# A change to a kernel

A Trainium2 kernel in raw Bass. Each change is traced through the code before it is run; then its result is given, and at the end why.

## The inputs

From the reference program:

~~~python
kernel_name = 'mk_decoder_preln_d1_seqx_r4_973a48'
~~~

The reference program's inputs, by name, type and shape:

~~~text
x: float32 [8, 512, 256]
ctx_1024: float32 [8, 512, 256]
L0_attn_W_in: float32 [768, 256]
L0_attn_W_out: float32 [256, 256]
L0_attn_f_w1: float32 [2, 64, 1]
L0_attn_f_b1: float32 [2, 64]
L0_attn_f_w2: float32 [2, 256, 64]
L0_attn_f_b2: float32 [2, 256]
L0_xattn_ifgate_w: float32 [16, 768]
L0_xattn_ifgate_b: float32 [16]
L0_xattn_outnorm_w: float32 [256]
L0_ffn_W1: float32 [1024, 256]
L0_ffn_b1: float32 [1024]
L0_ffn_W2: float32 [256, 1024]
L0_ffn_b2: float32 [256]
~~~

## The kernel

This version passes the check below. Parts that the changes do not touch are left out, as marked.

~~~python
from contextlib import ExitStack
import numpy as np
from concourse.bass import ds
from concourse import mybir
F32 = mybir.dt.float32
F32R = mybir.dt.float32r
BF16 = mybir.dt.bfloat16
ALU = mybir.AluOpType
ACT = mybir.ActivationFunctionType
AX_X = mybir.AxisListType.X
P = 128
B, L, D = 8, 512, 256
NT = L // P
KT = D // P
TILES = B * NT
PB = 2
STEPS = B // PB
NC = PB * D
HALF = L // 2
ORDER, HID = 2, 64
NFFT = 2 * L
FJ = 4
LN_EPS = 1e-5
NH, DH = 8, 32
BH = B * NH
CAP = 15.0
DEN_EPS, RMS_EPS = 5e-5, 1e-6
V1 = DH + 1
NPART = 3
NEG = -1e30
FF = 1024
FT = FF // P
Q_EPS = 1e-5
ROUND = 1.5 * 2.0**23
# ... lines 35 to 57 left out
def attention_tables():
    s, t = np.arange(P)[:, None], np.arange(P)[None, :]
    mask = np.tile(np.where(s <= t, 0.0, NEG), (1, NT)).astype(np.float32)
    chunk = np.zeros((NPART, NT, NH, NT, P), np.float32)
    for c in range(NT):
        chunk[:, c, :, c, :] = 1.0
    return mask, chunk.reshape(NPART * NT, NH * NT * P)
def tables():
    fwd, inv, filt, fsum = transform_tables()
    mask, chunk = attention_tables()
    time = np.ascontiguousarray(np.linspace(0.0, 1.0, L, dtype=np.float32).reshape(NT, P).T)
    head = np.arange(P)[:, None] // DH == np.arange(NH // KT * V1)[None, :] // V1
    heads = (head / np.sqrt(DH)).astype(np.float32)
    return {"fwd": fwd, "inv": inv, "filt": filt, "fsum": fsum, "time": time, "mask": mask, "chunk": chunk,
            "heads": heads}
class Count:
    def __init__(self, eng, sem):
        self.eng, self.sem, self.base, self.n = eng, sem, 0, 0
    def from_(self, base):
        self.base, self.n = base, 0
    def then(self, ins):
        self.n += 1
        ins.then_inc(self.sem, 1)
        self.eng.wait_ge(self.sem, self.base + self.n)
def rsqrt_newton(own, dve, out, v, y0, t):
    own.then(dve.tensor_tensor(t, y0, y0, ALU.mult))
    own.then(dve.tensor_tensor(t, t, v, ALU.mult))
    own.then(dve.tensor_scalar(t, t, -0.5, 1.5, ALU.mult, ALU.add))
    own.then(dve.tensor_tensor(out, y0, t, ALU.mult))
def decoder_layer(nc, x, ctx, w_in, w_out, f_w1, f_b1, f_w2, f_b2, ifw, ifb, onw, w1, b1, w2, b2,
                  c_fwd, c_inv, c_filt, c_fsum, c_time, c_mask, c_chunk, c_heads, out):
    NS = 2 * FJ + 1
    FC = NS * P
    HV = NH * V1
    GV = HV // KT
    PAIRS = (NT - 1) * NT // 2
    NEN = PAIRS + (NT - 1) + NT
    main = ExitStack()
    with main:
        def put(stack, name, shape, dt=F32):
            return stack.enter_context(nc.sbuf_tensor(name, shape, dt))
        def sem(name):
            return main.enter_context(nc.semaphore(name))
        def sb(name, shape, dt=F32):
            return put(main, name, shape, dt)
        bank = [main.enter_context(nc.psum_tensor(f"bank{i}", [P, 512], F32)) for i in range(8)]
        scr_q = nc.dram_tensor("scr_q", [B, P, KT * L], F32, kind="Internal").ap()
        scr_k = nc.dram_tensor("scr_k", [B, P, KT * L], F32, kind="Internal").ap()
        scr_a = nc.dram_tensor("scr_a", [NPART, NT, BH, P], BF16, kind="Internal").ap()
        scr_m = nc.dram_tensor("scr_m", [NPART, BH, L], BF16, kind="Internal").ap()
        res = sb("res", [P, TILES, D])
        ident = sb("ident", [P, P])
        mv = sb("mv", [P, TILES, 2])
        stats = sb("stats", [P, TILES, 6])
        rstd = sb("rstd", [P, TILES])
        var_eps = sb("var_eps", [P, TILES])
        lnv = sb("lnv", [P, TILES])
        y0 = sb("y0", [P, TILES])
        nwt = sb("nwt", [P, TILES])
# ... lines 117 to 123 left out
        gain = sb("gain", [P, D])
# ... lines 125 to 164 left out
        pb = ExitStack()
        ctx_s = put(pb, "ctx_s", [P, 2, NT, D])
# ... lines 167 to 170 left out
        heads = put(pb, "heads", [P, GV])
        en = put(pb, "en", [P, NEN, BH])
# ... lines 173 to 191 left out
        cv = put(pb, "cv", [P, 2, NT, NH, V1])
        edec = put(pb, "edec", [P, 2, L])
        pmat = put(pb, "pmat", [P, 2, L])
        vs = put(pb, "vs", [P, PAIRS, NH, V1])
        bd = put(pb, "bd", [P, KT, NT - 1, GV])
        inter = put(pb, "inter", [P, NT - 1, NH, V1])
        num = put(pb, "num", [P, NT, NH, V1])
        sq = put(pb, "sq", [P, NT, NH, DH])
        hout = put(pb, "hout", [P, NT, NH, DH])
        tiny = put(pb, "tiny", [P, 8, NT, NH])
# ... lines 202 to 222 left out
        s_var = sem("s_var")
        s_y0 = sem("s_y0")
        s_lnv = sem("s_lnv")
        s_qabs = sem("s_qabs")
        s_quant = sem("s_quant")
        s_rstd = sem("s_rstd")
# ... lines 229 to 254 left out
        s_lnv2 = sem("s_lnv2")
        s_y02 = sem("s_y02")
        s_var2 = sem("s_var2")
# ... lines 258 to 286 left out
        s_bl = [sem(f"s_bl{u}") for u in range(2)]
        s_cv = sem("s_cv")
        s_vs = sem("s_vs")
        s_sp = sem("s_sp")
        s_bd = sem("s_bd")
        s_ip = sem("s_ip")
        s_in = sem("s_in")
        s_sc = sem("s_sc")
        s_ed = sem("s_ed")
        s_pm = sem("s_pm")
        s_pv = sem("s_pv")
        s_n0 = sem("s_n0")
        s_num = sem("s_num")
        s_sqr = sem("s_sqr")
        s_vh = sem("s_vh")
        s_lh = sem("s_lh")
        s_yh = sem("s_yh")
        s_ra = sem("s_ra")
        s_st3 = sem("s_st3")
        own_b = sem("own_b")
        s_oned = sem("s_oned")
        s_var3 = sem("s_var3")
        s_lnv3 = sem("s_lnv3")
        s_y03 = sem("s_y03")
# ... lines 311 to 324 left out
        N_LDF, N_LDW, N_LDQ = 8, 3, 5
        WIN_JOBS, FS_COLS = 3, [(0, 512), (512, 1024), (1024, FC)]
        J_WOUT = WIN_JOBS
        J_GATE = J_WOUT + 1
        J_F2 = J_GATE + 1
        J_FS = J_F2 + 1
        J_H = J_FS + len(FS_COLS)
        J_SUM = J_H + NS
        J_W1 = J_SUM + 1
        J_W2 = J_W1 + FT // 2
        JOBS = J_W2 + FT // 2
        def copies(job):
            return job + 1 - (job >= J_SUM)
# ... lines 338 to 368 left out
            def load_ctx(b, u, signal):
                sp.dma_start(ctx_s[:, u], ctx[ds(b, 1)].rearrange("a (t p) d -> p (a t) d", p=P)).then_inc(signal, 16)
            def store_qk(b, u):
                sp.dma_start(scr_q[ds(b, 1)].rearrange("a p (k t) -> p (a k) t", k=KT), q_t[:, u]).then_inc(s_sq[u], 16)
                sp.dma_start(scr_k[ds(b, 1)].rearrange("a p (k t) -> p (a k) t", k=KT), k_t[:, u]).then_inc(s_sq[u], 16)
# ... lines 374 to 393 left out
            def load_batch(b, u):
                load_ctx(b, u, s_bl[u])
                sp.dma_start(q_t[:, u], scr_q[ds(b, 1)].rearrange("a p (k t) -> p (a k) t", k=KT)).then_inc(s_bl[u], 16)
                sp.dma_start(k_t[:, u], scr_k[ds(b, 1)].rearrange("a p (k t) -> p (a k) t", k=KT)).then_inc(s_bl[u], 16)
                sp.dma_start(a_st[0:NPART * NT, u], scr_a.rearrange("i c h s -> (i c) h s")[:, ds(b * NH, NH)]).then_inc(s_bl[u], 16)
                sp.dma_start(m_mv[NPART * NT:NPART * NT + NPART, u], scr_m[:, ds(b * NH, NH)]).then_inc(s_bl[u], 16)
# ... lines 400 to 412 left out
        def _(pool):
# ... lines 414 to 423 left out
            with pool.Fori(0, STEPS) as it:
                for g in range(ORDER * FJ):
# ... lines 426 to 429 left out
                    pool.tensor_tensor(spec[:, g % 2, 0], m[:, 0], m[:, 1], ALU.subtract)
                    pool.tensor_tensor(spec[:, g % 2, 1], m[:, 2], m[:, 3], ALU.add).then_inc(s_y, 1)
            pool.wait_ge(s_st2, STEPS)
            pool.memset(onesrow[:], 1.0).then_inc(s_one, 1)
            pool.memset(a_st[:], 1.0).then_inc(s_one, 1)
            pool.dma_start(mask[:], c_mask).then_inc(s_ldm, 16)
            for u in range(2):
                pool.dma_start(m_mv[0:NPART * NT, u], c_chunk.rearrange("r (h t) -> r h t", h=NH)).then_inc(s_ldm, 16)
            pool.wait_ge(s_scr, 16 * 2 * NPART)
            pool.wait_ge(s_en, 2)
            pool.memset(cv[:, :, :, :, DH:V1], 1.0).then_inc(s_oned, 1)
            with pool.Fori(0, B // 2) as it:
                for u in range(2):
                    b = it * 2 + u
                    pool.wait_ge(s_cv, b + 1)
                    pool.wait_ge(s_sp, 1 + it * 4 + 2 * u)
                    for c in range(NT - 1):
                        i0 = c * (c + 1) // 2
                        w = en[:, i0:i0 + c + 1, ds(b * NH, NH)].unsqueeze(3).to_broadcast([P, c + 1, NH, V1])
                        last = pool.tensor_tensor(vs[:, i0:i0 + c + 1], cv[:, u, 0:c + 1], w, ALU.mult)
                    last.then_inc(s_vs, 1)
            pool.wait_ge(s_st3, B)
            with pool.Fori(0, B // 2) as it:
                for u in range(2):
                    pool.wait_ge(s_ob, 1 + it * 4)
                    pool.tensor_tensor(rb[:, u], res[:, ds(it * (2 * NT) + u * NT, NT)],
                                       b2_bc[:].unsqueeze(1).to_broadcast([P, NT, D]), ALU.add).then_inc(s_rb, 1)
        @block.scalar
        def _(act):
# ... lines 459 to 462 left out
            act.wait_ge(s_var, 1)
            act.activation(lnv[:], var_eps[:], ACT.Ln).then_inc(s_lnv, 1)
            act.wait_ge(s_lnv, 1)
            act.activation(y0[:], lnv[:], ACT.Exp, scale=-0.5).then_inc(s_y0, 1)
            def copy_out(job, dst, src):
                act.wait_ge(s_prep, job + 1)
                act.activation(dst, src, ACT.Copy).then_inc(s_prepc, 1)
            for i in range(WIN_JOBS):
                copy_out(i, win_t[:, :, 2 * P * i:2 * P * (i + 1)], bank[i][:].rearrange("p (k n) -> p k n", k=KT))
# ... lines 472 to 475 left out
            act.activation(f2_z[0:HID, 0], bank[J_F2 % 8][0:HID, 0:D], ACT.Copy)
            act.activation(f2_z[HID:P, 1], bank[J_F2 % 8][HID:P, 0:D], ACT.Copy).then_inc(s_prepc, 1)
            for i, (c0, c1) in enumerate(FS_COLS):
                copy_out(J_FS + i, fs_t[:, c0:c1], bank[(J_FS + i) % 8][:, 0:c1 - c0])
# ... lines 480 to 488 left out
            with act.Fori(0, STEPS) as it:
# ... lines 490 to 504 left out
                for q in range(4):
                    act.wait_ge(s_hp, 1 + it * 4 + q + 1)
                    act.wait_ge(s_v2, 1 + it * 4)
                    act.activation(g2_t[:, q // KT, q % KT], bank[4 + q][:], ACT.Copy).then_inc(s_g2, 1)
                for nt in range(2):
                    act.wait_ge(s_yu, 1 + it * (ORDER * FJ) + FJ)
                    act.activation(even[:, nt], bank[4 + nt][:], ACT.Copy).then_inc(s_ev1, 1)
                for q in range(4):
                    act.wait_ge(s_yu, 1 + it * (ORDER * FJ) + 2 * FJ)
                    act.wait_ge(s_u, it * 2 + 2)
                    act.activation(even_q[:, q], bank[4 + q][:, 0:HALF], ACT.Copy).then_inc(s_ev2, 1)
            act.wait_ge(s_var2, 1)
            act.activation(lnv[:], var_eps[:], ACT.Ln).then_inc(s_lnv2, 1)
            act.wait_ge(s_lnv2, 1)
            act.activation(y0[:], lnv[:], ACT.Exp, scale=-0.5).then_inc(s_y02, 1)
            act.activation(identb[:], ident[:], ACT.Copy).then_inc(s_idb, 1)
            with act.Fori(0, B // 2) as it:
                for u in range(2):
                    act.wait_ge(s_sq[u], 1 + it * 32)
                    act.wait_ge(s_gg, 1 + it * 2)
                    for q in range(4):
                        act.wait_ge(s_gt, 1 + it * 8 + 4 * u + q + 1)
                        dst = (q_t if q < KT else k_t)[:, u, q % KT]
                        act.activation(dst, bank[4 * u + q][:], ACT.Copy).then_inc(s_gx, 1)
            act.wait_ge(s_bg, 1)
            act.wait_ge(s_rows, 2)
# ... lines 531 to 543 left out
            act.wait_ge(s_ms, 1)
            act.activation(ek[:, PAIRS + NT - 1:NEN].rearrange("h c s -> h (c s)"), msum[:], ACT.Exp, scale=-1.0).then_inc(s_ek, 1)
            for i, (n0, n1) in enumerate(((0, 8), (8, NEN))):
                act.wait_ge(s_ent, i + 1)
                act.activation(en[:, n0:n1], bank[2 + i][:, 0:(n1 - n0) * BH].rearrange("p (n r) -> p n r", r=BH), ACT.Copy).then_inc(s_en, 1)
            act.wait_ge(s_oned, 1)
            act.wait_ge(s_scr, 16 * 2 * NPART)
            with act.Fori(0, B // 2) as it:
                for u in range(2):
                    b = it * 2 + u
                    act.wait_ge(s_bl[u], it * 80 + 80)
                    act.wait_ge(s_pv, 1 + it * (2 * NH))
                    act.wait_ge(s_vs, 1 + it * 2)
                    act.activation(cv[:, u, :, :, 0:DH], ctx_s[:, u].rearrange("p t (h e) -> p t h e", h=NH), ACT.Copy).then_inc(s_cv, 1)
                    for h in range(NH):
                        n = it * (2 * NH) + u * NH + h
                        act.wait_ge(s_sc, n + 1)
                        act.wait_ge(s_pm, 1 + (n - 1 if u * NH + h else n))
                        act.activation(edec[:, h % 2], bank[2 + h % 2][:], ACT.Exp).then_inc(s_ed, 1)
                    act.wait_ge(s_pv, 1 + b * NH + NH)
                    act.wait_ge(s_ra, 1 + b)
                    act.activation(num[:, 0], bank[4][:, 0:HV].rearrange("p (h e) -> p h e", h=NH), ACT.Copy).then_inc(s_n0, 1)
                    act.wait_ge(s_num, 1 + b + 1)
                    act.wait_ge(s_n0, 1 + b + 1)
                    act.activation(sq[:], num[:, :, :, 0:DH], ACT.Square).then_inc(s_sqr, 1)
                    act.wait_ge(s_vh, b + 1)
                    act.activation(tiny[:, 4], tiny[:, 3], ACT.Ln).then_inc(s_lh, 1)
                    act.wait_ge(s_lh, b + 1)
                    act.activation(tiny[:, 5], tiny[:, 4], ACT.Exp, scale=-0.5).then_inc(s_yh, 1)
            act.wait_ge(s_var3, 1)
            act.activation(lnv[:], var_eps[:], ACT.Ln).then_inc(s_lnv3, 1)
            act.wait_ge(s_lnv3, 1)
            act.activation(y0[:], lnv[:], ACT.Exp, scale=-0.5).then_inc(s_y03, 1)
            with act.Fori(0, B // 2) as it:
                def upper(u):
                    for k in range(KT):
                        act.wait_ge(s_xp, 1 + it * 4 + 2 * u + k + 1)
                        act.wait_ge(s_fo, 1 + it * (2 * FT))
                        act.activation(x3h[:, u, k], bank[k][:], ACT.Copy).then_inc(s_xh, 1)
                upper(0)
                for u in range(2):
# ... lines 585 to 592 left out
        def _(pe):
            for s in (s_yu, s_hp, s_x, s_op, s_tp, s_vp, s_gt, s_gg, s_sp, s_pv, s_fo, s_xp):
                pe.sem_inc(s, 1)
            def begin(job):
                if job >= 8:
                    pe.wait_ge(s_prepc, copies(job - 8))
                return bank[job % 8]
# ... lines 600 to 693 left out
                def forward(o, j):
                    g = o * FJ + j
                    if g >= 2:
                        pe.wait_ge(s_xu, tile0 + g - 1)
                    is_even = j < FJ // 2
                    for cs in range(2):
                        pm = cs if is_even else 1 - cs
                        for nt in range(2):
                            last = pe.matmul(bank[2 * (g % 2) + cs][:], fwd[:, nt, j, cs], vf[:, pm, nt],
                                             start=(nt == 0), stop=(nt == 1))
                    last.then_inc(s_x, 1)
                def part(j, cs):
                    return cs if j < FJ // 2 else 1 - cs
                def backward1(j):
                    pe.wait_ge(s_y, 1 + tile0 + j + 1)
                    for cs in range(2):
                        for nt in range(2):
                            last = pe.matmul(bank[4 + 2 * part(j, cs) + nt][:], inv[:, j, cs, nt * P:(nt + 1) * P],
                                             spec[:, j % 2, cs], start=(j == 0), stop=(j == FJ - 1))
                    last.then_inc(s_yu, 1)
                def backward2(j):
                    pe.wait_ge(s_y, 1 + tile0 + FJ + j + 1)
                    for cs in range(2):
                        odd = part(j, cs)
                        for q in range(4):
                            last = pe.matmul(bank[4 + q][:, odd * HALF:(odd + 1) * HALF],
                                             spec[:, j % 2, cs, q * P:(q + 1) * P], inv[:, j, cs],
                                             start=(j == 0 and cs == 0), stop=(j == FJ - 1), skip_group_check=True)
                    last.then_inc(s_yu, 1)
# ... lines 723 to 785 left out
            with pe.Fori(0, B // 2) as it:
                for u in range(2):
                    b = it * 2 + u
                    def scores(h):
                        n = it * (2 * NH) + u * NH + h
                        rows = slice(DH * (h % (P // DH)), DH * (h % (P // DH)) + DH)
                        k = h // (P // DH)
                        pe.wait_ge(s_pm, 1 + (n - 1 if u * NH + h else n))
                        for c in range(NT):
                            t = slice(c * P, (c + 1) * P)
                            pe.matmul(bank[h % 2][:, t], k_t[rows, u, k, t], q_t[rows, u, k, t], start=True, stop=True)
                        pe.matmul(bank[2 + h % 2][:], identb[:], mask[:], start=True, stop=False)
                        pe.matmul(bank[2 + h % 2][:], a_st[:, u, h], m_mv[:, u, h], start=False, stop=True).then_inc(s_sc, 1)
# ... lines 799 to 804 left out
                    for k in range(KT):
# ... lines 806 to 810 left out
                        last.then_inc(s_sp, 1)
                    pe.wait_ge(s_bd, b * 2 + 2)
                    for c in range(1, NT):
                        for k in range(KT):
                            last = pe.matmul(bank[4 + c][:, k * GV:(k + 1) * GV], q_t[:, u, k, c * P:(c + 1) * P], bd[:, k, c - 1],
                                             start=True, stop=True)
                        last.then_inc(s_ip, 1)
                    pe.wait_ge(s_in, b * (NT - 1) + NT - 1)
                    for h in range(NH):
                        pe.wait_ge(s_pm, 1 + it * (2 * NH) + u * NH + h + 1)
                        for c in range(NT):
                            last = pe.matmul(bank[4 + c][:, h * V1:(h + 1) * V1], pmat[:, h % 2, c * P:(c + 1) * P], cv[:, u, c, h],
                                             start=True, stop=True)
                        last.then_inc(s_pv, 1)
                        if h + 2 < NH:
                            scores(h + 2)
            with pe.Fori(0, B // 2) as it:
                def turn(u):
                    pe.wait_ge(s_x3, it * 2 + u + 1)
                    pe.wait_ge(s_xl, 1 + it * 4 + 2 * u)
                    for k in range(KT):
                        for t in range(NT):
                            last = pe.transpose(bank[k][:, t * P:(t + 1) * P], x3[:, u, t, k * P:(k + 1) * P], ident[:])
                        last.then_inc(s_xp, 1)
                def hidden(u, f):
                    n = it * (2 * FT) + u * FT + f
                    pe.wait_ge(s_fr, 1 + (n - 3 if u * FT + f > 2 else it * (2 * FT)))
                    for k in range(KT):
                        for i, part_ in enumerate((x3h, x3l)):
                            last = pe.matmul(bank[2 + f % 4][:], wq1_t[:, k, f * P:(f + 1) * P], part_[:, u, k],
                                             start=(k == 0 and i == 0), stop=(k == KT - 1 and i == 1))
                    last.then_inc(s_fp, 1)
# ... lines 843 to 865 left out
        def _(dve):
# ... lines 867 to 870 left out
            for t in range(NT):
                dve.scalar_tensor_tensor(feat[:, t], fw1_bc[:], time[:, t:t + 1], fb1_bc[:], ALU.mult, ALU.add).then_inc(s_feat, 1)
            dve.wait_ge(s_ldx, 16 * B)
            for i in range(TILES):
# ... lines 875 to 879 left out
            dve.tensor_scalar(var_eps[:], mv[:, :, 1], LN_EPS, None, ALU.add).then_inc(s_var, 1)
# ... lines 881 to 883 left out
            for i, flat in enumerate((w1_flat, w2_flat)):
                dve.tensor_reduce(qsum[:, i:i + 1], flat, AX_X, ALU.add, apply_absolute_value=True).then_inc(s_qabs, 1)
            own.then(dve.tensor_scalar(gain[:], gain[:], 1.0, None, ALU.add))
            dve.wait_ge(s_y0, 1)
            rsqrt_newton(own, dve, rstd[:], var_eps[:], y0[:], nwt[:])
# ... lines 889 to 891 left out
            for i, flat in enumerate((w1_flat, w2_flat)):
                own.then(dve.tensor_scalar(flat, flat, qrec[:, i:i + 1], 1.0, ALU.mult, ALU.min))
                own.then(dve.tensor_scalar(flat, flat, -1.0, ROUND, ALU.max, ALU.add))
                dve.tensor_scalar(flat, flat, -ROUND, None, ALU.add).then_inc(s_quant, 1)
            dve.wait_ge(s_prep, JOBS)
            dve.wait_ge(s_prepc, copies(JOBS - 1))
            own = Count(dve, own_a)
            OWN_A = 2
            with dve.Fori(0, STEPS) as it:
# ... lines 901 to 910 left out
                def products(o, j):
                    g = o * FJ + j
                    tile = it * (ORDER * FJ) + g
                    dve.wait_ge(s_x, 1 + tile + 1)
                    dve.wait_ge(s_y, 1 + (tile - 1 if g else it * (ORDER * FJ)))
                    xc, xs = (bank[2 * (g % 2) + cs][:].rearrange("p (b d) -> p b d", b=PB) for cs in range(2))
                    h = [filt[:, o, n].unsqueeze(1).to_broadcast([P, PB, D]) for n in (j, FJ + j, 2 * FJ if j == 0 else j)]
                    for i, (spectrum, filter_) in enumerate(((xc, h[0]), (xs, h[1]), (xs, h[2]), (xc, h[1]))):
                        last = dve.tensor_tensor(prod[:, g % 2, i].rearrange("p (b d) -> p b d", b=PB), spectrum,
                                                 filter_, ALU.mult)
                    last.then_inc(s_xu, 1)
# ... lines 922 to 948 left out
                for q in range(4):
                    two = ds(it * (PB * NT) + 2 * q, 2)
                    dve.wait_ge(s_op, 1 + it * 4 + q + 1)
                    dve.tensor_tensor(res[:, two], res[:, two], bank[q][:].rearrange("p (t d) -> p t d", t=2),
                                      ALU.add).then_inc(s_res, 1)
                for q in range(4):
                    dve.wait_ge(s_res, 1 + it * 4 + q + 1)
# ... lines 956 to 960 left out
            def token_variances(signal):
                own.then([dve.bn_aggr(mv[:, i], stats[:, i]) for i in range(TILES)][-1])
                dve.tensor_scalar(var_eps[:], mv[:, :, 1], LN_EPS, None, ALU.add).then_inc(signal, 1)
            own = Count(dve, own_n)
            dve.wait_ge(s_st2, STEPS)
            token_variances(s_var2)
            own.then(dve.tensor_tensor(wkv[:], wg_t[:, KT:2 * KT], wg_t[:, 2 * KT:3 * KT], ALU.add))
            dve.wait_ge(s_y02, 1)
            rsqrt_newton(own, dve, rstd[:], var_eps[:], y0[:], nwt[:])
# ... lines 970 to 1001 left out
            own.then(dve.tensor_tensor_scan(mx[:], aw[:], aw[:], -3e38, ALU.max, ALU.max))
            dve.tensor_scalar(nmx[:], mx[:], -1.0, None, ALU.mult).then_inc(s_mx, 1)
            dve.tensor_tensor(msum[:], lf[:], mx[:], ALU.add).then_inc(s_ms, 1)
            dve.wait_ge(s_mx, 1)
            for parts, whole, r in ((ap3, aw, 0), (mp3, nmx, 2)):
# ... lines 1007 to 1012 left out
            OWN_B = 28
# ... lines 1014 to 1016 left out
            with dve.Fori(0, B // 2) as it:
                own.from_(it * OWN_B)
                for u in range(2):
                    b = it * 2 + u
                    row = ds(b * NH, NH)
                    for k in range(KT):
                        dve.wait_ge(s_sp, 1 + b * 2 + k + 1)
                        dve.tensor_tensor(bd[:, k], bank[4 + k][:, 0:(NT - 1) * GV].rearrange("p (c e) -> p c e", c=NT - 1),
                                          heads[:].unsqueeze(1).to_broadcast([P, NT - 1, GV]), ALU.mult).then_inc(s_bd, 1)
                    for c in range(1, NT):
                        dve.wait_ge(s_ip, b * (NT - 1) + c)
                        w = en[:, PAIRS + c - 1, row].unsqueeze(2).to_broadcast([P, NH, V1])
                        dve.tensor_tensor(inter[:, c - 1], bank[4 + c][:, 0:HV].rearrange("p (h e) -> p h e", h=NH), w,
                                          ALU.mult).then_inc(s_in, 1)
                    for h in range(NH):
                        n = it * (2 * NH) + u * NH + h
                        dve.wait_ge(s_ed, n + 1)
                        dve.wait_ge(s_pv, 1 + (n - 1 if u * NH + h else n))
                        dve.scalar_tensor_tensor(pmat[:, h % 2], bank[h % 2][:], float(DH) ** -0.5, edec[:, h % 2], ALU.mult,
                                                 ALU.mult).then_inc(s_pm, 1)
                    dve.wait_ge(s_pv, 1 + b * NH + NH)
                    dve.wait_ge(s_in, b * (NT - 1) + NT - 1)
                    for c in range(1, NT):
                        last = dve.tensor_tensor(num[:, c], bank[4 + c][:, 0:HV].rearrange("p (h e) -> p h e", h=NH),
                                                 inter[:, c - 1], ALU.add)
                    last.then_inc(s_num, 1)
                    dve.wait_ge(s_num, 1 + b + 1)
                    dve.wait_ge(s_n0, 1 + b + 1)
                    total = num[:, :, :, DH]
                    den, rden, ms, v, y, tmp, f = (tiny[:, i] for i in (0, 1, 2, 3, 5, 6, 7))
                    own.then(dve.scalar_tensor_tensor(den, total, -1.0, total, ALU.mult, ALU.max))
                    own.then(dve.tensor_tensor(den, den, en[:, PAIRS + NT - 1:NEN, row], ALU.max))
                    own.then(dve.tensor_scalar(den, den, DEN_EPS, None, ALU.add))
                    own.then(dve.reciprocal(rden, den))
                    dve.wait_ge(s_sqr, b + 1)
                    own.then(dve.tensor_reduce(ms, sq[:], AX_X, ALU.add))
                    own.then(dve.tensor_tensor(ms, ms, rden, ALU.mult))
                    own.then(dve.tensor_tensor(ms, ms, rden, ALU.mult))
                    dve.tensor_scalar(v, ms, 1.0 / DH, RMS_EPS, ALU.mult, ALU.add).then_inc(s_vh, 1)
                    dve.wait_ge(s_yh, b + 1)
                    rsqrt_newton(own, dve, f, v, y, tmp)
                    own.then(dve.tensor_tensor(f, f, rden, ALU.mult))
                    own.then(dve.tensor_tensor(hout[:], num[:, :, :, 0:DH], f.unsqueeze(3).to_broadcast([P, NT, NH, DH]), ALU.mult))
                    flat = hout[:].rearrange("p t h e -> p t (h e)")
                    own.then(dve.tensor_tensor(flat, flat, gain[:].unsqueeze(1).to_broadcast([P, NT, D]), ALU.mult))
                    tiles = ds(it * (2 * NT) + u * NT, NT)
                    dve.tensor_tensor(res[:, tiles], res[:, tiles], flat, ALU.add).then_inc(s_ra, 1)
                    dve.wait_ge(s_ra, 1 + b + 1)
                    for t in range(NT):
                        one = ds(it * (2 * NT) + u * NT + t, 1)
                        last = dve.bn_stats(stats[:, one], res[:, one])
                    last.then_inc(s_st3, 1)
                assert own.n == OWN_B
            own = Count(dve, own_f)
            dve.wait_ge(s_st3, B)
            token_variances(s_var3)
            dve.wait_ge(s_y03, 1)
            rsqrt_newton(own, dve, rstd[:], var_eps[:], y0[:], nwt[:])
            with dve.Fori(0, B // 2) as it:
                def normalise(u):
                    dve.wait_ge(s_xp, 1 + it * 4)
                    for t in range(NT):
                        one = ds(it * (2 * NT) + u * NT + t, 1)
                        last = dve.tensor_scalar(x3[:, u, t:t + 1], res[:, one], mv[:, one, 0], rstd[:, one], ALU.subtract, ALU.mult)
                    last.then_inc(s_x3, 1)
                def lower(u):
                    for k in range(KT):
                        dve.wait_ge(s_xh, it * 4 + 2 * u + k + 1)
                        dve.wait_ge(s_fo, 1 + it * (2 * FT))
                        dve.tensor_tensor(x3l[:, u, k], bank[k][:], x3h[:, u, k].bitcast(F32), ALU.subtract).then_inc(s_xl, 1)
# ... lines 1087 to 1105 left out
_INS = ['x', 'ctx_1024', 'L0_attn_W_in', 'L0_attn_W_out', 'L0_attn_f_w1', 'L0_attn_f_b1', 'L0_attn_f_w2',
        'L0_attn_f_b2', 'L0_xattn_ifgate_w', 'L0_xattn_ifgate_b', 'L0_xattn_outnorm_w', 'L0_ffn_W1', 'L0_ffn_b1',
        'L0_ffn_W2', 'L0_ffn_b2']
def kernel(**inputs):
# ... lines 1110 to 1115 left out
    args = [nc.dram_tensor(name, a.shape, mybir.dt.from_np(a.dtype), kind="ExternalInput").ap()
            for name, a in arrays.items()]
    args.append(nc.dram_tensor("out_0_dram", (B, L, D), F32, kind="ExternalOutput").ap())
# ... lines 1119 to 1122 left out
~~~

## The check

Each version is built for the chip and then run in the instruction-level simulator with its race detector on. The run must end, and the outputs must be finite and agree with the reference within bounds. A version can fail by a data race, a semaphore race, a deadlock, NaN or inf, wrong values, a read of memory that it has not written, or a refusal by the build. The simulator fills memory that was never written with NaN and refuses most reads of bytes that still belong to an earlier tile. The race detector takes semaphore waits and drains, with what follows from them, as order. Queue order serves between TensorE's matmuls and transposes, except in the row-tile case below; on another engine it does not order a compute instruction's write after an earlier compute instruction's read, whatever the distance. It also counts as data races, when nothing orders them, two engines on one PSUM bank and 32-partition quadrant, reads included; two matmuls from different row tiles of one tiling mode into one bank and quadrant; and two Pool instructions in which different Q7 cores both read or both write the same 16 partitions, the cores being counted from each operand's start partition. A wait on an engine's compute instruction covers its earlier compute instructions. Most reads of SBUF or PSUM bytes last written under another tensor's name are refused, padding included.

## Change 1, to the kernel above

~~~diff
--- before.py
+++ after.py
@@ -4,6 +4,7 @@
 from concourse import mybir
 F32 = mybir.dt.float32
 F32R = mybir.dt.float32r
+I32 = mybir.dt.int32
 BF16 = mybir.dt.bfloat16
 ALU = mybir.AluOpType
 ACT = mybir.ActivationFunctionType
@@ -26,6 +27,7 @@
 CAP = 15.0
 DEN_EPS, RMS_EPS = 5e-5, 1e-6
 V1 = DH + 1
+PADH = 2
 NPART = 3
 NEG = -1e30
 FF = 1024
@@ -79,11 +81,12 @@
         self.n += 1
         ins.then_inc(self.sem, 1)
         self.eng.wait_ge(self.sem, self.base + self.n)
-def rsqrt_newton(own, dve, out, v, y0, t):
-    own.then(dve.tensor_tensor(t, y0, y0, ALU.mult))
-    own.then(dve.tensor_tensor(t, t, v, ALU.mult))
-    own.then(dve.tensor_scalar(t, t, -0.5, 1.5, ALU.mult, ALU.add))
-    own.then(dve.tensor_tensor(out, y0, t, ALU.mult))
+def inverse_root(own, dve, y, v, t):
+    own.then(dve.tensor_scalar(y.bitcast(I32), v.bitcast(I32), -0.5, float(0x5F3759DF), ALU.mult, ALU.add))
+    for _ in range(3):
+        own.then(dve.tensor_tensor(t, y, y, ALU.mult))
+        own.then(dve.scalar_tensor_tensor(t, t, -0.5, v, ALU.mult, ALU.mult))
+        own.then(dve.scalar_tensor_tensor(y, t, 1.5, y, ALU.add, ALU.mult))
 def decoder_layer(nc, x, ctx, w_in, w_out, f_w1, f_b1, f_w2, f_b2, ifw, ifb, onw, w1, b1, w2, b2,
                   c_fwd, c_inv, c_filt, c_fsum, c_time, c_mask, c_chunk, c_heads, out):
     NS = 2 * FJ + 1
@@ -111,8 +114,6 @@
         stats = sb("stats", [P, TILES, 6])
         rstd = sb("rstd", [P, TILES])
         var_eps = sb("var_eps", [P, TILES])
-        lnv = sb("lnv", [P, TILES])
-        y0 = sb("y0", [P, TILES])
         nwt = sb("nwt", [P, TILES])
         win_t = sb("win_t", [P, KT, 3 * D])
         wout_t = sb("wout_t", [P, KT, D])
@@ -189,13 +190,13 @@
         rem = put(pg, "rem", [BH, 4, L])
         onesrow = put(pg, "onesrow", [BH, L])
         pg.close()
-        cv = put(pb, "cv", [P, 2, NT, NH, V1])
+        cv = put(pb, "cv", [P, 2, NT, NH + PADH, V1])
         edec = put(pb, "edec", [P, 2, L])
         pmat = put(pb, "pmat", [P, 2, L])
         vs = put(pb, "vs", [P, PAIRS, NH, V1])
         bd = put(pb, "bd", [P, KT, NT - 1, GV])
         inter = put(pb, "inter", [P, NT - 1, NH, V1])
-        num = put(pb, "num", [P, NT, NH, V1])
+        num = put(pb, "num", [P, 2, NT, NH, V1])
         sq = put(pb, "sq", [P, NT, NH, DH])
         hout = put(pb, "hout", [P, NT, NH, DH])
         tiny = put(pb, "tiny", [P, 8, NT, NH])
@@ -220,12 +221,8 @@
         s_silu = sem("s_silu")
         s_prep = sem("s_prep")
         s_prepc = sem("s_prepc")
-        s_var = sem("s_var")
-        s_y0 = sem("s_y0")
-        s_lnv = sem("s_lnv")
         s_qabs = sem("s_qabs")
         s_quant = sem("s_quant")
-        s_rstd = sem("s_rstd")
         own_p = sem("own_p")
         s_xn = sem("s_xn")
         s_tp = sem("s_tp")
@@ -252,9 +249,6 @@
         s_res = sem("s_res")
         s_out = sem("s_out")
         s_st2 = sem("s_st2")
-        s_lnv2 = sem("s_lnv2")
-        s_y02 = sem("s_y02")
-        s_var2 = sem("s_var2")
         own_n = sem("own_n")
         s_cl = [sem(f"s_cl{u}") for u in range(2)]
         s_qn = sem("s_qn")
@@ -298,16 +292,10 @@
         s_n0 = sem("s_n0")
         s_num = sem("s_num")
         s_sqr = sem("s_sqr")
-        s_vh = sem("s_vh")
-        s_lh = sem("s_lh")
-        s_yh = sem("s_yh")
         s_ra = sem("s_ra")
         s_st3 = sem("s_st3")
         own_b = sem("own_b")
         s_oned = sem("s_oned")
-        s_var3 = sem("s_var3")
-        s_lnv3 = sem("s_lnv3")
-        s_y03 = sem("s_y03")
         own_f = sem("own_f")
         own_c = sem("own_c")
         s_x3 = sem("s_x3")
@@ -437,7 +425,8 @@
                 pool.dma_start(m_mv[0:NPART * NT, u], c_chunk.rearrange("r (h t) -> r h t", h=NH)).then_inc(s_ldm, 16)
             pool.wait_ge(s_scr, 16 * 2 * NPART)
             pool.wait_ge(s_en, 2)
-            pool.memset(cv[:, :, :, :, DH:V1], 1.0).then_inc(s_oned, 1)
+            pool.memset(cv[:, :, :, 0:NH, DH:V1], 1.0)
+            pool.memset(cv[:, :, :, NH:NH + PADH], 0.0).then_inc(s_oned, 1)
             with pool.Fori(0, B // 2) as it:
                 for u in range(2):
                     b = it * 2 + u
@@ -446,7 +435,7 @@
                     for c in range(NT - 1):
                         i0 = c * (c + 1) // 2
                         w = en[:, i0:i0 + c + 1, ds(b * NH, NH)].unsqueeze(3).to_broadcast([P, c + 1, NH, V1])
-                        last = pool.tensor_tensor(vs[:, i0:i0 + c + 1], cv[:, u, 0:c + 1], w, ALU.mult)
+                        last = pool.tensor_tensor(vs[:, i0:i0 + c + 1], cv[:, u, 0:c + 1, 0:NH], w, ALU.mult)
                     last.then_inc(s_vs, 1)
             pool.wait_ge(s_st3, B)
             with pool.Fori(0, B // 2) as it:
@@ -460,10 +449,6 @@
                 act.sem_inc(s, 1)
             act.wait_ge(s_feat, NT)
             act.activation(feat[:], feat[:], ACT.Silu).then_inc(s_silu, 1)
-            act.wait_ge(s_var, 1)
-            act.activation(lnv[:], var_eps[:], ACT.Ln).then_inc(s_lnv, 1)
-            act.wait_ge(s_lnv, 1)
-            act.activation(y0[:], lnv[:], ACT.Exp, scale=-0.5).then_inc(s_y0, 1)
             def copy_out(job, dst, src):
                 act.wait_ge(s_prep, job + 1)
                 act.activation(dst, src, ACT.Copy).then_inc(s_prepc, 1)
@@ -513,10 +498,6 @@
                     act.wait_ge(s_yu, 1 + it * (ORDER * FJ) + 2 * FJ)
                     act.wait_ge(s_u, it * 2 + 2)
                     act.activation(even_q[:, q], bank[4 + q][:, 0:HALF], ACT.Copy).then_inc(s_ev2, 1)
-            act.wait_ge(s_var2, 1)
-            act.activation(lnv[:], var_eps[:], ACT.Ln).then_inc(s_lnv2, 1)
-            act.wait_ge(s_lnv2, 1)
-            act.activation(y0[:], lnv[:], ACT.Exp, scale=-0.5).then_inc(s_y02, 1)
             act.activation(identb[:], ident[:], ACT.Copy).then_inc(s_idb, 1)
             with act.Fori(0, B // 2) as it:
                 for u in range(2):
@@ -548,32 +529,34 @@
                 act.activation(en[:, n0:n1], bank[2 + i][:, 0:(n1 - n0) * BH].rearrange("p (n r) -> p n r", r=BH), ACT.Copy).then_inc(s_en, 1)
             act.wait_ge(s_oned, 1)
             act.wait_ge(s_scr, 16 * 2 * NPART)
-            with act.Fori(0, B // 2) as it:
-                for u in range(2):
-                    b = it * 2 + u
-                    act.wait_ge(s_bl[u], it * 80 + 80)
-                    act.wait_ge(s_pv, 1 + it * (2 * NH))
-                    act.wait_ge(s_vs, 1 + it * 2)
-                    act.activation(cv[:, u, :, :, 0:DH], ctx_s[:, u].rearrange("p t (h e) -> p t h e", h=NH), ACT.Copy).then_inc(s_cv, 1)
-                    for h in range(NH):
-                        n = it * (2 * NH) + u * NH + h
-                        act.wait_ge(s_sc, n + 1)
-                        act.wait_ge(s_pm, 1 + (n - 1 if u * NH + h else n))
-                        act.activation(edec[:, h % 2], bank[2 + h % 2][:], ACT.Exp).then_inc(s_ed, 1)
-                    act.wait_ge(s_pv, 1 + b * NH + NH)
-                    act.wait_ge(s_ra, 1 + b)
-                    act.activation(num[:, 0], bank[4][:, 0:HV].rearrange("p (h e) -> p h e", h=NH), ACT.Copy).then_inc(s_n0, 1)
-                    act.wait_ge(s_num, 1 + b + 1)
-                    act.wait_ge(s_n0, 1 + b + 1)
-                    act.activation(sq[:], num[:, :, :, 0:DH], ACT.Square).then_inc(s_sqr, 1)
-                    act.wait_ge(s_vh, b + 1)
-                    act.activation(tiny[:, 4], tiny[:, 3], ACT.Ln).then_inc(s_lh, 1)
-                    act.wait_ge(s_lh, b + 1)
-                    act.activation(tiny[:, 5], tiny[:, 4], ACT.Exp, scale=-0.5).then_inc(s_yh, 1)
-            act.wait_ge(s_var3, 1)
-            act.activation(lnv[:], var_eps[:], ACT.Ln).then_inc(s_lnv3, 1)
-            act.wait_ge(s_lnv3, 1)
-            act.activation(y0[:], lnv[:], ACT.Exp, scale=-0.5).then_inc(s_y03, 1)
+            def values(turn, u):
+                act.wait_ge(s_bl[u], turn * 80 + 80)
+                act.wait_ge(s_pv, 1 + (turn * (2 * NH) + u * NH - (0 if u == 0 else NH)))
+                act.wait_ge(s_vs, 1 + turn * 2)
+                act.activation(cv[:, u, :, 0:NH, 0:DH], ctx_s[:, u].rearrange("p t (h e) -> p t h e", h=NH), ACT.Copy).then_inc(s_cv, 1)
+            def decays(turn, u, more=True):
+                b = turn * 2 + u
+                for h in range(NH):
+                    n = turn * (2 * NH) + u * NH + h
+                    act.wait_ge(s_sc, n + 1)
+                    act.wait_ge(s_pm, 1 + (n - 1 if u * NH + h else n))
+                    act.activation(edec[:, h % 2], bank[2 + h % 2][:], ACT.Exp).then_inc(s_ed, 1)
+                    if h == NH // 2 and more:
+                        values(turn + u, 1 - u)
+                act.wait_ge(s_pv, 1 + b * NH + NH)
+                act.wait_ge(s_ra, 1 + turn * 2)
+                act.activation(num[:, u, 0], bank[4][:, 0:HV].rearrange("p (h e) -> p h e", h=NH), ACT.Copy).then_inc(s_n0, 1)
+                act.wait_ge(s_num, 1 + b + 1)
+                act.wait_ge(s_n0, 1 + b + 1)
+                act.wait_ge(s_ra, 1 + b)
+                act.activation(sq[:], num[:, u, :, :, 0:DH], ACT.Square).then_inc(s_sqr, 1)
+            values(0, 0)
+            with act.Fori(0, B // 2 - 1) as it:
+                decays(it, 0)
+                decays(it, 1)
+            decays(B // 2 - 1, 0)
+            decays(B // 2 - 1, 1, more=False)
+            act.wait_ge(s_st3, B)
             with act.Fori(0, B // 2) as it:
                 def upper(u):
                     for k in range(KT):
@@ -819,8 +802,8 @@
                     for h in range(NH):
                         pe.wait_ge(s_pm, 1 + it * (2 * NH) + u * NH + h + 1)
                         for c in range(NT):
-                            last = pe.matmul(bank[4 + c][:, h * V1:(h + 1) * V1], pmat[:, h % 2, c * P:(c + 1) * P], cv[:, u, c, h],
-                                             start=True, stop=True)
+                            last = pe.matmul(bank[4 + c][:, h * V1:(h + 1 + PADH) * V1], pmat[:, h % 2, c * P:(c + 1) * P],
+                                             cv[:, u, c, h:h + 1 + PADH].rearrange("p h e -> p (h e)"), start=True, stop=True)
                         last.then_inc(s_pv, 1)
                         if h + 2 < NH:
                             scores(h + 2)
@@ -877,15 +860,14 @@
             for i in range(TILES):
                 last = dve.bn_aggr(mv[:, i], stats[:, i])
             own.then(last)
-            dve.tensor_scalar(var_eps[:], mv[:, :, 1], LN_EPS, None, ALU.add).then_inc(s_var, 1)
+            own.then(dve.tensor_scalar(var_eps[:], mv[:, :, 1], LN_EPS, None, ALU.add))
+            inverse_root(own, dve, rstd[:], var_eps[:], nwt[:])
             dve.wait_ge(s_ldq, 16 * N_LDQ)
             w1_flat = w1_nat[:].rearrange("p i c -> p (i c)")
             w2_flat = w2_nat[:].rearrange("p i c -> p (i c)")
             for i, flat in enumerate((w1_flat, w2_flat)):
                 dve.tensor_reduce(qsum[:, i:i + 1], flat, AX_X, ALU.add, apply_absolute_value=True).then_inc(s_qabs, 1)
             own.then(dve.tensor_scalar(gain[:], gain[:], 1.0, None, ALU.add))
-            dve.wait_ge(s_y0, 1)
-            rsqrt_newton(own, dve, rstd[:], var_eps[:], y0[:], nwt[:])
             dve.wait_ge(s_prep, J_SUM + 1)
             own.then(dve.tensor_scalar(qden[:], bank[J_SUM % 8][:, 0:2], 1.0 / (FF * D), Q_EPS, ALU.mult, ALU.add))
             own.then(dve.reciprocal(qrec[:], qden[:]))
@@ -958,15 +940,16 @@
                         last = dve.bn_stats(stats[:, one], res[:, one])
                 last.then_inc(s_st2, 1)
                 assert own.n == OWN_A
-            def token_variances(signal):
-                own.then([dve.bn_aggr(mv[:, i], stats[:, i]) for i in range(TILES)][-1])
-                dve.tensor_scalar(var_eps[:], mv[:, :, 1], LN_EPS, None, ALU.add).then_inc(signal, 1)
+            def token_roots():
+                for i in range(TILES):
+                    last = dve.bn_aggr(mv[:, i], stats[:, i])
+                own.then(last)
+                own.then(dve.tensor_scalar(var_eps[:], mv[:, :, 1], LN_EPS, None, ALU.add))
+                inverse_root(own, dve, rstd[:], var_eps[:], nwt[:])
             own = Count(dve, own_n)
             dve.wait_ge(s_st2, STEPS)
-            token_variances(s_var2)
+            token_roots()
             own.then(dve.tensor_tensor(wkv[:], wg_t[:, KT:2 * KT], wg_t[:, 2 * KT:3 * KT], ALU.add))
-            dve.wait_ge(s_y02, 1)
-            rsqrt_newton(own, dve, rstd[:], var_eps[:], y0[:], nwt[:])
             with dve.Fori(0, B // 2) as it:
                 for u in range(2):
                     dve.wait_ge(s_gt, 1 + it * 8)
@@ -1010,68 +993,80 @@
                 own.then(dve.tensor_tensor(rem[:, r + 1], rem[:, r], parts[:, 1], ALU.subtract))
                 dve.tensor_copy(parts[:, 2], rem[:, r + 1]).then_inc(s_parts, 1)
             own = Count(dve, own_b)
-            OWN_B = 28
+            OWN_B = 21
             dve.wait_ge(s_en, 2)
             dve.wait_ge(s_scr, 16 * 2 * NPART)
             dve.wait_ge(s_lda, 16)
-            with dve.Fori(0, B // 2) as it:
-                own.from_(it * OWN_B)
-                for u in range(2):
-                    b = it * 2 + u
-                    row = ds(b * NH, NH)
-                    for k in range(KT):
-                        dve.wait_ge(s_sp, 1 + b * 2 + k + 1)
-                        dve.tensor_tensor(bd[:, k], bank[4 + k][:, 0:(NT - 1) * GV].rearrange("p (c e) -> p c e", c=NT - 1),
-                                          heads[:].unsqueeze(1).to_broadcast([P, NT - 1, GV]), ALU.mult).then_inc(s_bd, 1)
-                    for c in range(1, NT):
-                        dve.wait_ge(s_ip, b * (NT - 1) + c)
-                        w = en[:, PAIRS + c - 1, row].unsqueeze(2).to_broadcast([P, NH, V1])
-                        dve.tensor_tensor(inter[:, c - 1], bank[4 + c][:, 0:HV].rearrange("p (h e) -> p h e", h=NH), w,
-                                          ALU.mult).then_inc(s_in, 1)
-                    for h in range(NH):
-                        n = it * (2 * NH) + u * NH + h
-                        dve.wait_ge(s_ed, n + 1)
-                        dve.wait_ge(s_pv, 1 + (n - 1 if u * NH + h else n))
-                        dve.scalar_tensor_tensor(pmat[:, h % 2], bank[h % 2][:], float(DH) ** -0.5, edec[:, h % 2], ALU.mult,
-                                                 ALU.mult).then_inc(s_pm, 1)
-                    dve.wait_ge(s_pv, 1 + b * NH + NH)
-                    dve.wait_ge(s_in, b * (NT - 1) + NT - 1)
-                    for c in range(1, NT):
-                        last = dve.tensor_tensor(num[:, c], bank[4 + c][:, 0:HV].rearrange("p (h e) -> p h e", h=NH),
-                                                 inter[:, c - 1], ALU.add)
-                    last.then_inc(s_num, 1)
-                    dve.wait_ge(s_num, 1 + b + 1)
-                    dve.wait_ge(s_n0, 1 + b + 1)
-                    total = num[:, :, :, DH]
-                    den, rden, ms, v, y, tmp, f = (tiny[:, i] for i in (0, 1, 2, 3, 5, 6, 7))
-                    own.then(dve.scalar_tensor_tensor(den, total, -1.0, total, ALU.mult, ALU.max))
-                    own.then(dve.tensor_tensor(den, den, en[:, PAIRS + NT - 1:NEN, row], ALU.max))
-                    own.then(dve.tensor_scalar(den, den, DEN_EPS, None, ALU.add))
-                    own.then(dve.reciprocal(rden, den))
-                    dve.wait_ge(s_sqr, b + 1)
-                    own.then(dve.tensor_reduce(ms, sq[:], AX_X, ALU.add))
-                    own.then(dve.tensor_tensor(ms, ms, rden, ALU.mult))
-                    own.then(dve.tensor_tensor(ms, ms, rden, ALU.mult))
-                    dve.tensor_scalar(v, ms, 1.0 / DH, RMS_EPS, ALU.mult, ALU.add).then_inc(s_vh, 1)
-                    dve.wait_ge(s_yh, b + 1)
-                    rsqrt_newton(own, dve, f, v, y, tmp)
-                    own.then(dve.tensor_tensor(f, f, rden, ALU.mult))
-                    own.then(dve.tensor_tensor(hout[:], num[:, :, :, 0:DH], f.unsqueeze(3).to_broadcast([P, NT, NH, DH]), ALU.mult))
-                    flat = hout[:].rearrange("p t h e -> p t (h e)")
-                    own.then(dve.tensor_tensor(flat, flat, gain[:].unsqueeze(1).to_broadcast([P, NT, D]), ALU.mult))
-                    tiles = ds(it * (2 * NT) + u * NT, NT)
-                    dve.tensor_tensor(res[:, tiles], res[:, tiles], flat, ALU.add).then_inc(s_ra, 1)
-                    dve.wait_ge(s_ra, 1 + b + 1)
-                    for t in range(NT):
-                        one = ds(it * (2 * NT) + u * NT + t, 1)
-                        last = dve.bn_stats(stats[:, one], res[:, one])
-                    last.then_inc(s_st3, 1)
+            def finish(b, u):
+                own.from_(b * OWN_B)
+                row = ds(b * NH, NH)
+                total = num[:, u, :, :, DH]
+                den, rden, ms, v, tmp, f = (tiny[:, i] for i in range(6))
+                flat = hout[:].rearrange("p t h e -> p t (h e)")
+                own.then(dve.scalar_tensor_tensor(den, total, -1.0, total, ALU.mult, ALU.max))
+                own.then(dve.tensor_tensor(den, den, en[:, PAIRS + NT - 1:NEN, row], ALU.max))
+                own.then(dve.tensor_scalar(den, den, DEN_EPS, None, ALU.add))
+                own.then(dve.reciprocal(rden, den))
+                yield
+                dve.wait_ge(s_sqr, b + 1)
+                own.then(dve.tensor_reduce(ms, sq[:], AX_X, ALU.add))
+                yield
+                own.then(dve.tensor_tensor(ms, ms, rden, ALU.mult))
+                own.then(dve.tensor_tensor(ms, ms, rden, ALU.mult))
+                own.then(dve.tensor_scalar(v, ms, 1.0 / DH, RMS_EPS, ALU.mult, ALU.add))
+                inverse_root(own, dve, f, v, tmp)
+                own.then(dve.tensor_tensor(f, f, rden, ALU.mult))
+                yield
+                own.then(dve.tensor_tensor(hout[:], num[:, u, :, :, 0:DH], f.unsqueeze(3).to_broadcast([P, NT, NH, DH]), ALU.mult))
+                yield
+                own.then(dve.tensor_tensor(flat, flat, gain[:].unsqueeze(1).to_broadcast([P, NT, D]), ALU.mult))
+                yield
+                dve.tensor_tensor(res[:, ds(b * NT, NT)], res[:, ds(b * NT, NT)], flat, ALU.add).then_inc(s_ra, 1)
+                yield
+                dve.wait_ge(s_ra, 1 + b + 1)
+                for t in range(NT):
+                    last = dve.bn_stats(stats[:, ds(b * NT + t, 1)], res[:, ds(b * NT + t, 1)])
+                last.then_inc(s_st3, 1)
                 assert own.n == OWN_B
+                yield
+            def batch(turn, u, before):
+                b = turn * 2 + u
+                row = ds(b * NH, NH)
+                steps = iter(before)
+                for k in range(KT):
+                    dve.wait_ge(s_sp, 1 + b * 2 + k + 1)
+                    dve.tensor_tensor(bd[:, k], bank[4 + k][:, 0:(NT - 1) * GV].rearrange("p (c e) -> p c e", c=NT - 1),
+                                      heads[:].unsqueeze(1).to_broadcast([P, NT - 1, GV]), ALU.mult).then_inc(s_bd, 1)
+                for c in range(1, NT):
+                    dve.wait_ge(s_ip, b * (NT - 1) + c)
+                    w = en[:, PAIRS + c - 1, row].unsqueeze(2).to_broadcast([P, NH, V1])
+                    dve.tensor_tensor(inter[:, c - 1], bank[4 + c][:, 0:HV].rearrange("p (h e) -> p h e", h=NH), w,
+                                      ALU.mult).then_inc(s_in, 1)
+                for h in range(NH):
+                    n = turn * (2 * NH) + u * NH + h
+                    dve.wait_ge(s_ed, n + 1)
+                    dve.wait_ge(s_pv, 1 + (n - 1 if u * NH + h else n))
+                    dve.scalar_tensor_tensor(pmat[:, h % 2], bank[h % 2][:], float(DH) ** -0.5, edec[:, h % 2], ALU.mult,
+                                             ALU.mult).then_inc(s_pm, 1)
+                    next(steps, None)
+                dve.wait_ge(s_pv, 1 + b * NH + NH)
+                dve.wait_ge(s_in, b * (NT - 1) + NT - 1)
+                for c in range(1, NT):
+                    last = dve.tensor_tensor(num[:, u, c], bank[4 + c][:, 0:HV].rearrange("p (h e) -> p h e", h=NH),
+                                             inter[:, c - 1], ALU.add)
+                last.then_inc(s_num, 1)
+                dve.wait_ge(s_num, 1 + b + 1)
+                dve.wait_ge(s_n0, 1 + b + 1)
+            batch(0, 0, ())
+            with dve.Fori(0, B // 2 - 1) as it:
+                batch(it, 1, finish(it * 2, 0))
+                batch(it + 1, 0, finish(it * 2 + 1, 1))
+            batch(B // 2 - 1, 1, finish(B - 2, 0))
+            for _ in finish(B - 1, 1):
+                pass
             own = Count(dve, own_f)
             dve.wait_ge(s_st3, B)
-            token_variances(s_var3)
-            dve.wait_ge(s_y03, 1)
-            rsqrt_newton(own, dve, rstd[:], var_eps[:], y0[:], nwt[:])
+            token_roots()
             with dve.Fori(0, B // 2) as it:
                 def normalise(u):
                     dve.wait_ge(s_xp, 1 + it * 4)
~~~

### Trace

1. The diff in order, with no judgement yet.
 - It adds `I32` and `PADH = 2`.
 - `rsqrt_newton` is replaced by `inverse_root`: an integer seed plus three rounds, 1 + 3*3 = 10 counted DVE instructions.
 - `lnv` and `y0` go; `cv` gets 10 head slots per chunk; `num` gets a leading dimension of 2.
 - Semaphores `s_var*`, `s_lnv*`, `s_y0*`, `s_vh`, `s_lh`, `s_yh`, `s_rstd` go.
 - Pool: the ones memset is limited to heads 0:8, a zero memset covers heads 8:10, and the `vs` read is limited to 0:8.
 - ACT: the Ln/Exp pairs go, and the batch loop becomes `values` and `decays`, with `values` called inside `decays` at h == 4.
 - PE: the `pmat` by `cv` matmul covers three heads' columns in banks 4..7.
 - DVE: the prologue roots move, `token_roots` is added, and the batch loop splits into `batch` and a generator `finish`, with `OWN_B = 21`.

2. `inverse_root`. The seed reads `v.bitcast(I32)`, converts it to fp32, multiplies by -0.5, adds 0x5F3759DF and writes int32. fp32 rounding above 2^24 costs low mantissa bits of the seed only, and three Newton rounds absorb that. A round computes t = y*y, then t = -0.5*t*v, then y = (t + 1.5)*y, which is the right recurrence. Every instruction goes through `own.then`, so each read follows a waited write. Both `tensor_scalar` and `scalar_tensor_tensor` act on SBUF tiles. No fault is found here.

3. `rstd` is rewritten in `token_roots`. Could DVE readers from the previous phase still be open? `dve.wait_ge(s_st2, STEPS)` and later `dve.wait_ge(s_st3, B)` wait on later DVE instructions, which cover the earlier ones. Lines 889 to 891 and the gate loop are left out and are not guessed at.

4. `cv` padding. The strides are now 330 floats per chunk and 33 per head. Head h = 7 reads slots 7:10, of which 8 and 9 are zeroed by Pool under the name `cv`. The chain is Pool `s_oned`, then ACT `wait_ge(s_oned, 1)`, then `s_ed`, then DVE `s_pm`, then PE. The first of the two memsets carries no increment, but a wait on a later instruction of the engine covers it. The two write disjoint bytes, and both start at partition 0.

5. PE output columns. Head 0 writes 0:99, head 4 writes 132:231, head 7 writes 231:330, all within the 512 of one bank. Head h's columns are also written by heads h-1 and h-2 with `start=True`, and head h's own matmul comes last. PSUM writes land in issue order on TensorE, as the Trainium skill's PSUM page states, so the final value is right. Head 0 reads slots 1 and 2, which the one `values` activation has filled together with slot 0.

6. DVE `finish`. Counted instructions: 4 + 1 + 3 + 10 + 1 + 1 + 1 = 21, matching `OWN_B`. It has 7 yields, and `batch` calls `next` 8 times, so the assertion and the last `s_st3` are reached. `own.from_(b * OWN_B)` gives 0, 21, 42 and so on, in batch order 0, 1, 2, ..., 7. With the final `finish(B - 1, 1)` all eight batches are finished.

7. Buffers around `finish`. Could ACT overwrite `sq` before `finish(b-1)` reads it? ACT waits `s_ra >= 1 + b`, which follows `finish(b-1)`. For `num[:, u, 0]`, ACT waits `s_ra >= 1 + turn*2`; at turn 1, u = 0 that is 3, so batches 0 and 1 are finished. DVE runs `finish(1)` within batch 2's heads, needing only `s_sqr >= 2`, which ACT gives at the end of `decays(0, 1)`. That closes both the order and the liveness of this pair.

8. The ACT call sequence. `values(0,0)`; turn 0: `decays(0,0)` calls `values(0 + 0, 1)`, and `decays(0,1)` calls `values(0 + 1, 0)`. A middle trip, it = 1, calls `values(1,1)` and `values(2,0)`. The tail calls `values(3,1)` and then nothing. Each batch gets exactly one `values`.

9. Are the waits in `values` satisfiable at these new places? The line is `act.wait_ge(s_pv, 1 + (turn * (2 * NH) + u * NH - (0 if u == 0 else NH)))`. Numbers:
 - `values(0,0)`: 1. PE's initial `sem_inc` meets it.
 - `values(0,1)`: 1 + 0 + 8 - 8 = 1. Met.
 - `values(1,0)`: 1 + 16 + 0 - 0 = 17.
 - `values(1,1)`: 1 + 16 + 8 - 8 = 17.
 PE adds one to `s_pv` per head, eight per batch, on top of the initial 1. So 17 means all eight heads of batches 0 and 1.

10. Where does ACT stand when it asks for 17? It is inside `decays(0,1)`, just after h = 4, n = 12. It has issued 13 increments of `s_ed`; heads 5, 6 and 7 of batch 1 come after `values(1,0)` in its queue. DVE for n = 13 needs `dve.wait_ge(s_ed, n + 1)`, that is 14, and stops at 13. PE for h = 5 of batch 1 needs `s_pm >= 1 + 0 + 8 + 5 + 1 = 15`; DVE has brought `s_pm` to 1 + 13 = 14. PE has therefore finished batch 1's heads 0 to 4, and `s_pv` stands at 1 + 8 + 5 = 14. ACT waits for 17.

11. Could anything else raise `s_pv` or supply `edec`? The unchanged DVE wait `s_pv >= 1 + b * NH + NH` fixes eight increments per batch. `edec` is written only by ACT's Exp. Even one unseen extra count on `s_ed` would let only one more head through, to `s_pv` = 15, still below 17. The cycle is closed: ACT on PE's head 7, PE on DVE's `pmat`, DVE on ACT's `edec`. The last read of `cv[:, 0]` by PE was in batch 0, at `s_pv` = 9, so the wait asks for a whole batch more than that reuse needs.

12. Remaining places. `s_vs >= 3` in `values(1,0)` needs batch 1's `vs`, which needs `s_cv` = 2 and batch 1's `s_sp`, both available. The `s_bl[0] >= 160` wait depends on left-out SP lines. SBUF grows by 2112 + 4224 bytes less 256; the total cannot be formed from the printed lines.

13. Weighing. The roots, the padding, the generator counts and the `num` double buffer all trace clean on the printed lines. The `s_pv` wait of 17 at h = 4 of batch 1 cannot be met on any schedule, and nothing earlier is certain to fail. The forecast is a hang in the cross-attention batch loop during its first trip, with ACT, DVE and PE waiting on each other.

Verdict before the run: it deadlocks (chance of passing: 2 in 100).

### Result

The version deadlocked.

~~~text
DeadlockException: Deadlock detected!
simulate(): machine quiescent with 40 timeline(s) still parked — deadlock:
  core 0 I-1818: parked on SemWait { wait: SyncWait { sync_type: semaphore, id: 179, ant_name: Some("s_pm"), wait_mode: sem_ge_reg, wait_value: None, wait_reg: Some("PE_tmp_1815") }, receive_overhead_ns: 29 }
  core 0 I-3160: parked on SemWait { wait: SyncWait { sync_type: semaphore, id: 178, ant_name: Some("s_ed"), wait_mode: sem_ge_reg, wait_value: None, wait_reg: Some("DVE_tmp_3157") }, receive_overhead_ns: 11 }
  core 0 I-4040: parked on SemWait { wait: SyncWait { sync_type: semaphore, id: 180, ant_name: Some("s_pv"), wait_mode: sem_ge_reg, wait_value: None, wait_reg: Some("SP_tmp_212") }, receive_overhead_ns: 0 }
[cut]
~~~

## Trying a fix

Steps 9 to 11 found it. The printed waits fit: PE on `s_pm` (`PE_tmp_1815`), DVE on `s_ed` (`DVE_tmp_3157`); ACT's own line is likely in the cut part. The `s_pv` line is SP's (`SP_tmp_212`). For `u` = 0 the subtraction must be `NH`, except in `values(0, 0)`.

~~~diff
--- before.py
+++ after.py
@@ -530,7 +530,7 @@
             act.wait_ge(s_oned, 1)
             act.wait_ge(s_scr, 16 * 2 * NPART)
-            def values(turn, u):
+            def values(turn, u, first=False):
                 act.wait_ge(s_bl[u], turn * 80 + 80)
-                act.wait_ge(s_pv, 1 + (turn * (2 * NH) + u * NH - (0 if u == 0 else NH)))
+                act.wait_ge(s_pv, 1 if first else 1 + (turn * (2 * NH) + u * NH - NH))
                 act.wait_ge(s_vs, 1 + turn * 2)
                 act.activation(cv[:, u, :, 0:NH, 0:DH], ctx_s[:, u].rearrange("p t (h e) -> p t h e", h=NH), ACT.Copy).then_inc(s_cv, 1)
@@ -551,5 +551,5 @@
                 act.wait_ge(s_ra, 1 + b)
                 act.activation(sq[:], num[:, u, :, :, 0:DH], ACT.Square).then_inc(s_sqr, 1)
-            values(0, 0)
+            values(0, 0, first=True)
             with act.Fori(0, B // 2 - 1) as it:
                 decays(it, 0)
~~~

`values(1, 0)` now waits for 1 + 16 - 8 = 9, the end of batch 0, which ACT already awaited in `decays(0, 0)`. That count still covers PE's last read of `cv[:, 0]`, and `u` = 1 keeps its counts. The main risk is the left-out SP wait on `s_pv`: if it asks for batch 1 before loading batch 2, `s_bl[0]` at 160 would hang in the same place. Numerical agreement of the new roots is a smaller risk. Chance of passing: 83 in 100.

The patched version passed the check.

The run confirms the cure: no deadlock and outputs within bounds; the patched version was not run on a chip. The doubt about left-out SP lines did not come true. The patch gives up no part of the change, and the early `values` calls stay. That the subtraction "must be `NH`" was too strict: by the counts of step 10, any count from 9 to 14 in `values(1, 0)` covers the last read of `cv[:, 0]` and can be reached (only 9 was run). `act.wait_ge(s_vs, 1 + turn * 2)` may likewise ask for one batch more than `u` = 0 reuse needs; it is satisfiable.

## Why change 1 failed

The rule comes from the code: a semaphore wait cannot need work queued behind it on its own engine. Before the change the `cv` write stood ahead of the head loop, where ACT had already passed `act.wait_ge(s_pv, 1 + b * NH + NH)` for the batch before. ScalarE's queue is strict FIFO by the PSUM page of the Trainium skill, so a chip would hang as well (not run).

The trace in hindsight. The trace's forecast was right. Steps 9 and 10 decided it, and their numbers recount correctly.

Step 12 is false in one phrase: "which needs `s_cv` = 2 and batch 1's `s_sp`". Pool waits for `1 + it * 4 + 2 * u` = 3, the initial 1 plus two from batch 0. Its conclusion that `s_vs` is satisfiable stands.

The `s_bl[0] >= 160` doubt rested on left-out SP lines. The patched version leaves that wait and every SP line alone and passes, so the wait can be met. The space doubt did not come true either.

To carry over. When a write for the next batch is moved into the current batch's loop on an in-order engine, recompute its reuse wait at the new place and check that the count can be reached without any work queued behind the wait on that engine. The count must cover the last reader of that buffer slot, unless an earlier wait or drain of that engine already does; on a semaphore like `s_pv`, which one engine's compute instructions raise one by one, a larger one is also safe as long as it can be reached in this way.
